# A change to a kernel

A Trainium2 kernel in raw Bass. Each change is traced through the code before it is run; then its result is given, and at the end why.

## The kernel

This version passes the check below. Parts that the changes do not touch are left out, as marked.

~~~python
from contextlib import ExitStack
import concourse.bass as bass
from concourse import mybir
F32 = mybir.dt.float32
BF16 = mybir.dt.bfloat16
F32R = mybir.dt.float32r
I32 = mybir.dt.int32
ALU = mybir.AluOpType
ACT = mybir.ActivationFunctionType
AX = mybir.AxisListType
P = 128
D = 256
DC = D // P
B = 2
S = 512
M = 1024
T = B * S
NT = T // P
QT = S // P
CT = B * M
NCT = CT // P
CH = 512
# ... lines 23 to 32 left out
HG = 2
KT = M // P
PARTS = 2
PROD = 3
HALF_P = P // HG
SHIFT_ROWS = 2
SQ = 32
KQ_BUFS = 4
# ... lines 41 to 82 left out
LN_HOLDS = {3: 8, 4: 16}
MIX_BANKS = {"r": (0, 1), "v0": (2, 3), "k1": (6, 7), "v1": (4, 5, 2, 3)}
SECOND_TOKENS_AT, SECOND_BANKS = 3, 2
GATHERED_HOLDS = 19
# ... lines 87 to 94 left out
PBUFS = 4
KCHUNKS = PREP0[4]
PREP_BANKS = (2, 3, 4, 5)
# ... lines 98 to 110 left out
def schedule(l):
# ... lines 112 to 123 left out
    def turn(kind, *what):
# ... lines 125 to 145 left out
        before, last_in[k] = last_in[k], ring
# ... lines 147 to 203 left out
E_MOE, F_MOE = 8, 1024
FM = F_MOE // P
CAP = 176
SUB = CAP // 2
OVER = (T - 1) // CAP
SLOT_ROWS = -(-(E_MOE + OVER) * CAP // P) * P
UP_PER_BANK = CH // CAP
MOE_BUFS = 3
F_GLU = 1024
NF = F_GLU // P
GC = F_GLU
UP_FS = GC // (2 * DC * P)
UP_CHUNKS = NF // UP_FS
# ... lines 217 to 224 left out
GLU_CHUNKS = W3_FIRST + W3_CHUNKS
SCAN_EACH = -(-GLU_CHUNKS // E_MOE)
# ... lines 227 to 238 left out
def build(nc, io):
    with ExitStack() as ctx:
# ... lines 241 to 246 left out
        value_bank = ctx.enter_context(nc.psum_tensor("value_bank", [P, CH], F32))
        bank = [st_bank[:, i, :] for i in range(len(SCORE_BANKS))] + [max_bank[:, i, :] for i in range(2 * HG)] + [value_bank[:, :]]
# ... lines 249 to 253 left out
        slot_out = nc.dram_tensor("slot_out", [SLOT_ROWS, D], F32).ap()
        x = sb("x", [P, NT, D])
        xn = sb("xn", [P, NT, D])
        xnT = sb("xnT", [P, DC, T])
        with nc.sbuf_tensor("ctxT", [P, DC, CT], F32) as ctxT:
# ... lines 259 to 261 left out
        scan_bits = ctxT[:, 1, GC:2 * GC].bitcast(I32)
        ident = sb("ident", [P, P])
        identb = sb("identb", [P, P], BF16)
        onesf = sb("onesf", [P, P])
        onesb = sb("onesb", [P, P], BF16)
        zero_row = sb("zero_row", [P, D // 2])
        before = sb("before", [P, P], BF16)
# ... lines 269 to 284 left out
        class Region:
            def __init__(self, at=0):
                self.at = at
            def take(self, shape, dt=F32):
                n = 1
                for s in shape:
                    n *= s
                words = n if dt in (F32, F32R, I32) else (n + 1) // 2
                ap = arena[:, self.at:self.at + words]
                self.at += words
                assert self.at <= ARENA, self.at
                if dt != F32:
                    ap = ap.bitcast(dt)
                if len(shape) == 2:
                    ap = ap.rearrange("p (a b) -> p a b", a=shape[0])
                elif len(shape) == 3:
                    ap = ap.rearrange("p (a b c) -> p a b c", a=shape[0], b=shape[1])
                elif len(shape) == 4:
                    ap = ap.rearrange("p (a b c d) -> p a b c d", a=shape[0], b=shape[1], c=shape[2])
                return ap
# ... lines 305 to 322 left out
        consts_ready, tanh_ready = sem("consts_ready"), sem("tanh_ready")
# ... lines 324 to 328 left out
        sum_ready, sum_mm, flag_ready = sem("sum_ready"), sem("sum_mm"), sem("flag_ready")
# ... lines 330 to 341 left out
        kq_ld, shift_ld = ([sem(f"{n}{i}") for i in range(KQ_BUFS)] for n in ("kq_ld", "shift_ld"))
        ones_rows = sem("ones_rows")
        max_mm, max_red, max_fin, max_tr, max_lo = (sem(n) for n in ("max_mm", "max_red", "max_fin", "max_tr", "max_lo"))
        st_mm, exp_ready, pv_mm, pv_done = sem("st_mm"), sem("exp_ready"), sem("pv_mm"), sem("pv_done")
# ... lines 346 to 352 left out
        onehot_ready, rank_mm, slots_ready, scattered, over_ready = (sem(n) for n in (
            "onehot_ready", "rank_mm", "slots_ready", "scattered", "over_ready"))
        units_done, gathered = sem("units_done"), [sem(f"gathered{b}") for b in range(B)]
        unit_w = [sem(f"unit_w{i}") for i in range(MOE_BUFS)]
        unit_x = [sem(f"unit_x{i}") for i in range(2)]
        unit_tr, unit_xT, unit_up, unit_hid, unit_down, unit_y = (sem(n) for n in (
            "unit_tr", "unit_xT", "unit_up", "unit_hid", "unit_down", "unit_y"))
        unit_yT, unit_turn, over_yT, over_turn = (sem(n) for n in ("unit_yT", "unit_turn", "over_yT", "over_turn"))
        unit_st = [sem(f"unit_st{i}") for i in range(2)]
        over_w, over_tr, over_xT, over_up, over_hid, over_down, over_y, over_st = (sem(n) for n in (
            "over_w", "over_tr", "over_xT", "over_up", "over_hid", "over_down", "over_y", "over_st"))
        glu_raw = [sem(f"glu_raw{i}") for i in range(GLU_RAW)]
        scan_done, tokens_split, gated_high = sem("scan_done"), sem("tokens_split"), sem("gated_high")
# ... lines 366 to 414 left out
        low_flags = sb("low_flags", [1, 2], I32)
        KQ_AT = 2 * NF * CH
# ... lines 417 to 434 left out
        mw1 = [r.take([DC, F_MOE]) for _ in range(MOE_BUFS)]
        mw2 = [r.take([FM, D]) for _ in range(MOE_BUFS)]
        small_at = r.at
        unit_in = Region(KQ_AT - 2 * D).take([E_MOE, 2, D])
        assert KQ_AT - 2 * D + E_MOE * 2 * D <= KQ_AT + (KQ_BUFS - 1) * M + CH
        r = Region()
        unit_inT = [r.take([DC, CAP]) for _ in range(2)]
        hid = [r.take([FM, CAP]) for _ in range(2)]
        unit_out = [r.take([2, D]) for _ in range(2)]
        unit_outT = [r.take([DC, CAP]) for _ in range(2)]
# ... lines 445 to 450 stand in the diff
        lgm, lgz, idx2 = r.take([NT, 1]), r.take([NT, 1]), r.take([NT, 1])
        gate_tok, rank_tok, base_tok, over_tok, is_over = (r.take([NT]) for _ in range(5))
        first_best, den, unit_base, over_base, counts = (r.take([E_MOE]) for _ in range(5))
        sums = [r.take([2 * E_MOE]) for _ in range(4)]
        over_n, over_end = sums[0][:, E_MOE:], sums[3][:, E_MOE:]
        assert E_MOE == 2 ** 3
        onehot_b = r.take([NT, E_MOE], BF16)
        limits = r.take([OVER, E_MOE])
        low_sum = r.take([1])
        over_cmp, over_f = r.take([OVER, E_MOE]), r.take([OVER + 2])
# ... lines 461 to 466 stand in the diff
        assert r.at >= after_att
        g_raw = [r.take([GC]) for _ in range(GLU_RAW)]
        gsc = r.take([4, NF])
# ... lines 470 to 472 left out
        assert r.at <= TAIL_AT
        r = Region(after_att)
# ... lines 475 to 504 left out
            def link(self, ins):
                self.n += 1
                ins.then_inc(self.s, 1)
                self.eng.wait_ge(self.s, self.n)
        def bc(ap, shape):
            return ap.to_broadcast(shape)
        def by_row(prod):
            return prod.rearrange("p j e -> p (j e)").rearrange("p (e j) -> p e j", j=WIN)
        def expert_part(eng, e, part):
            i, half = e % MOE_BUFS, part % 2
            if part < 2:
                eng.dma_start(mw1[i][:, half], io["w1"][e][half * P:(half + 1) * P, :]).then_inc(unit_w[i], 16)
            else:
                fs = slice(half * FM // 2, (half + 1) * FM // 2)
                eng.dma_start(mw2[i][:, fs], io["w2"][e].rearrange("(c p) n -> p c n", p=P)[:, fs]).then_inc(unit_w[i], 16)
# ... lines 520 to 532 left out
        def _(sp):
            def ld(dst, src, s):
                sp.dma_start(dst, src).then_inc(s, 16)
# ... lines 536 to 577 left out
            sp.wait_ge(flag_ready, 1)
# ... lines 579 to 616 left out
            def load_rows(l, g, dst, src, cols):
                H, dh, _ = ATT[l]
                gi, h0 = GROUP0[l] + g, (g % (H // HG)) * HG
                for i in range(HG):
                    head = src[(h0 + i) * dh:(h0 + i + 1) * dh, :, cols].rearrange("d c t -> (d c) t")
                    at = i * HALF_P + SHIFT_ROWS
                    sp.dma_start(dst[at:at + PROD * dh].bitcast(F32), head).then_inc(kq_ld[gi % KQ_BUFS], 16)
            def keys_load(l, g):
                gi, b = GROUP0[l] + g, g // (ATT[l][0] // HG)
                if l == 2 and g < KQ_BUFS:
                    sp.wait_ge(kq_clear, GROUP0[l] + l + (0 if g else KQ_BUFS))
                elif g < KQ_BUFS:
                    sp.wait_ge(kq_clear, cleared(l, g) if g else cleared(l, 0) - 1)
                else:
                    sp.wait_ge(st_mm, HG * KT * (gi - KQ_BUFS + 1))
                load_rows(l, g, Kc[gi % KQ_BUFS], kparts[l], slice(b * M, (b + 1) * M))
            def first_queries(l):
# ... lines 634 to 636 left out
                for h in range(HG):
                    for c in range(PARTS):
                        at = h * HALF_P + SHIFT_ROWS + c
                        sp.dma_start(Qc[0][at:at + PROD * (dh - 1) + 1:PROD].bitcast(F32), qph[k % 2][0][h * dh:(h + 1) * dh].bitcast(F32)).then_inc(kq_ld[0], 16)
            def queries_load(l, g):
# ... lines 642 to 644 left out
                else:
                    sp.wait_ge(st_mm, HG * KT * (gi - KQ_BUFS + 1))
# ... lines 647 to 649 left out
            def shift_load(l, g):
                gi = GROUP0[l] + g
                sp.wait_ge(max_lo, gi + 1)
                for i in range(SHIFT_ROWS):
                    sp.dma_start(Qc[gi % KQ_BUFS][i:i + HALF_P + 1:HALF_P].bitcast(F32).rearrange("h (q n) -> h q n", q=QT),
                                 shp[gi % 2][i][0:HG * QT].bitcast(F32)).then_inc(shift_ld[gi % KQ_BUFS], 16)
            def keys_stored(l):
                for i in range(PBUFS):
                    sp.wait_ge(prep_st[i], 16 * PARTS * (PREP0[l + 1] // PBUFS))
# ... lines 659 to 661 left out
            def attention_loads(l):
# ... lines 663 to 670 left out
                for g in range(ng):
                    if g + 1 < ng:
                        shift_load(l, g + 1)
                    if g + KQ_BUFS < ng:
                        keys_load(l, g + KQ_BUFS)
                        queries_load(l, g + KQ_BUFS)
            def unit_rows(dram, n):
                return dram[n * CAP:(n + 1) * CAP, :].rearrange("(s p) d -> p s d", p=SUB)
            def moe_loads():
                sp.wait_ge(slots_zeroed, 32)
                sp.wait_ge(scattered, 16 * NT)
                for e in range(1, E_MOE):
                    ld(unit_in[0:SUB, e], unit_rows(slot_in, e), unit_x[min(e - 1, 1)])
                for e in range(E_MOE):
# ... lines 685 to 702 stand in the diff
                with sp.If(over):
                    units_stored()
                    for j in range(OVER):
                        if j:
                            sp.wait_ge(over_y, j)
                        e = sp.value_load(over_i[0:1, j:j + 1], min_val=0, max_val=E_MOE - 1)
                        sp.dma_start(mw1[0], io["w1"][bass.ds(e, 1)].rearrange("o (c p) n -> p (o c) n", p=P)).then_inc(over_w, 16)
                        sp.dma_start(mw2[0], io["w2"][bass.ds(e, 1)].rearrange("o (c p) n -> p (o c) n", p=P)).then_inc(over_w, 16)
                        sp.dma_start(unit_in[0:SUB, 0], unit_rows(slot_in, E_MOE + j)).then_inc(over_w, 16)
                        sp.wait_ge(over_y, j + 1)
# ... lines 713 to 718 stand in the diff
                    glu_chunk_load(sp, n)
            def mix_loads():
                sp.wait_ge(x_ready, 6 * NT)
# ... lines 722 to 730 left out
            for slots in (slot_in, slot_out):
                sp.dma_start(slots.rearrange("(p a) d -> p (a d)", p=P).rearrange("p (k d) -> p k d", d=D // 2),
                             bc(zero_row[:].unsqueeze(1), [P, SLOT_ROWS // P * 2, D // 2])).then_inc(slots_zeroed, 16)
# ... lines 734 to 743 left out
        def _(pool):
            ch = Chain(pool, chain_pool)
            ch.link(pool.memset(ident[:], 0.0))
            ch.link(pool.affine_select(out=ident[:], in_=ident[:], compare_op=ALU.not_equal, fill=1.0, base=0,
                                       pattern=[[-1, P]], channel_multiplier=1))
            pool.tensor_copy(identb[:], ident[:]).then_inc(consts_ready, 1)
            pool.memset(onesf[:], 1.0).then_inc(consts_ready, 1)
            pool.iota(a_iref, pattern=[[0, NT * H0], [1, NK]], base=LEFT, channel_multiplier=0).then_inc(consts_ready, 1)
            pool.iota(a_ipos[:, 0:NT * WIN], pattern=[[0, B], [P, QT], [1, WIN]], base=-BACK, channel_multiplier=1).then_inc(consts_ready, 1)
            pool.iota(a_ipos[:, NT * WIN:], pattern=[[0, B], [P, QT]], base=0, channel_multiplier=1).then_inc(consts_ready, 1)
# ... lines 754 to 762 left out
            pool.wait_ge(consts_ready, 5)
            ch.link(pool.memset(onesb[:], 1.0))
            pool.affine_select(out=before[:], in_=onesb[:], compare_op=ALU.is_gt, fill=0.0, base=0,
                               pattern=[[1, P]], channel_multiplier=-1).then_inc(consts_ready, 1)
# ... lines 767 to 769 left out
            for n in range(2 * NT):
# ... lines 771 to 774 left out
                if n < NT:
                    pool.wait_ge(q0_ready, t // 2 + 1)
                    pool.tensor_tensor(a_prod[n % 2], a_win[n % NWIN], bc(a_q0[:, t, :].unsqueeze(1), [P, WIN, D]), ALU.mult).then_inc(prod_ready, 1)
                else:
                    pool.wait_ge(attw_ready, t + 1)
                    pool.tensor_tensor(by_row(a_prod[n % 2]).rearrange("p (h d) j -> p j h d", h=H0), a_win[n % NWIN].rearrange("p j (h d) -> p j h d", h=H0),
                                       bc(a_A[t % 3].rearrange("p h j -> p j h").unsqueeze(3), [P, WIN, H0, HD0]), ALU.mult).then_inc(prod_ready, 1)
            def shift_rows(l, g, shifts, contexts):
# ... lines 783 to 786 left out
                pool.wait_ge(st_mm, HG * KT * (gi - KQ_BUFS + 1))
# ... lines 788 to 793 left out
            def queries_zero(l, g):
                pool.memset(Qc[(GROUP0[l] + g) % KQ_BUFS].bitcast(F32), 0.0).then_inc(kq_clear, 1)
            def attention(l):
                shifts, contexts = GROUP0[l], 0
                for step in schedule(l):
                    if step[0] == "shift":
                        gi = GROUP0[l] + step[1]
                        pool.wait_ge(max_tr, gi + 1)
                        if gi >= 2:
                            pool.wait_ge(shift_ld[(gi - 2) % KQ_BUFS], 16 * SHIFT_ROWS * ((gi - 2) // KQ_BUFS + 1))
# ... lines 804 to 810 left out
                    elif step[0] == "normal" and step[1] < NGROUPS[l] - 1:
                        _, g, read = step
                        n, dh = (GROUP0[l] + g) // 2, ATT[l][1]
                        b, h0 = g // (ATT[l][0] // HG), (g % (ATT[l][0] // HG) - 1) * HG
                        pool.wait_ge(exp_ready, RING0[l] + read)
# ... lines 816 to 819 left out
                        pool.tensor_tensor(dst, sums[:, :, :, 0:dh], bc(rsum_p.unsqueeze(3), [P, QT, 2 * HG, dh]), ALU.mult).then_inc(norm_ready, 1)
# ... lines 821 to 827 left out
            for l in ATT:
# ... lines 829 to 831 left out
                if l == 2:
                    for h in range(2):
                        for f in range(NF):
                            pool.wait_ge(gated_high, h * NF + f + 1)
                            pool.tensor_tensor(g_a[0][1][:, f, :], g_tmp[f % 2], g_a[0][0][:, f, :].bitcast(F32), ALU.subtract).then_inc(act_split, 1)
                    pool.wait_ge(glu_mm, BLOCKS + NF)
# ... lines 838 to 845 stand in the diff
                    for t in range(NT):
                        pool.indirect_dma_start(slot_in, bass.IndirectOffsetOnAxis(slot_i[:, t:t + 1], 0), xn[:, t, :], None).then_inc(scattered, 16)
                    pool.wait_ge(unit_xT, E_MOE)
                    for g in range(1, KQ_BUFS):
                        keys_minus_ones(2, g)
                    for g in range(KQ_BUFS):
                        queries_zero(2, g)
                    pool.wait_ge(scan_done, GLU_CHUNKS)
                    keys_minus_ones(2, 0).then_inc(kq_clear, 1)
                    pool.wait_ge(units_done, 1)
                    for t in range(NT):
                        pool.indirect_dma_start(xn[:, t, :], None, slot_out, bass.IndirectOffsetOnAxis(slot_i[:, t:t + 1], 0)).then_inc(gathered[t // QT], 16)
        @block.scalar
        def _(act):
# ... lines 860 to 870 left out
            def kv0_store(n):
                b, i = KV_SEQ[n] // KT, KV_SEQ[n] % KT
                act.wait_ge(kv0_ready, n + 1)
                src = a_kv0[n % 4]
                act.dma_start(kv_table[b, BACK + i * P:BACK + (i + 1) * P, :], src).then_inc(table_written[n % 4], 16)
                if i == KT - 1:
                    act.dma_start(kv_table[b, 0:BACK, :], src[P - BACK:P]).then_inc(table_written[n % 4], 16)
# ... lines 878 to 893 left out
            def row_weights(t):
# ... lines 895 to 897 left out
                act.activation(a_W[:, t], a_W[:, t], ACT.Relu, scale=-1.0, bias=onesf[:, 0:1]).then_inc(w_ready, 1)
# ... lines 899 to 940 left out
            def prepare(k):
# ... lines 942 to 947 left out
                src, dst = bank[PREP_BANKS[k % 4]][0:n, :], a_parts[k % PBUFS][0:n, 0]
# ... lines 949 to 986 left out
            def q_store(l, k, i):
# ... lines 988 to 991 left out
                act.dma_start(rows[:, PARTS:] if i else rows[:, 0:PARTS],
                              bc(qph[k % 2][i][0:n].bitcast(F32).unsqueeze(1), [n, copies, CH])).then_inc(qp_st[k % 2], 16)
            def first_rests(l):
# ... lines 995 to 997 left out
                for h in range(HG):
                    at = h * HALF_P + SHIFT_ROWS + PARTS
                    act.dma_start(Qc[0][at:at + PROD * (dh - 1) + 1:PROD].bitcast(F32), qph[k % 2][1][h * dh:(h + 1) * dh].bitcast(F32)).then_inc(kq_ld[0], 16)
# ... lines 1001 to 1012 left out
            def clipped(b, c, gates):
                act.wait_ge(rk_mm, 4 * b + c + 1)
                act.activation(kact[:, c, b * CH:(b + 1) * CH], gates, ACT.Relu).then_inc(rk_relu, 1)
# ... lines 1016 to 1092 left out
            act.wait_ge(lg_exp_in, 1)
            act.activation(lge, lgs, ACT.Exp).then_inc(lg_exp, 1)
            act.wait_ge(prepv_mm, NCT + 2)
            for l in (2, 3):
# ... lines 1097 to 1109 stand in the diff
                        act.wait_ge(scan_done, n - GLU_RAW + 1)
                    act.dma_start(scan_buf[n % GLU_RAW], io["glu_w"][n]).then_inc(glu_raw[n % GLU_RAW], 16)
            scan_loads(0, 1)
            for e in range(E_MOE):
                hidden(e, unit_up, unit_hid, unit_down)
                scan_loads(1 + e * SCAN_EACH, 1 + (e + 1) * SCAN_EACH)
            act.wait_ge(over_ready, 1)
# ... lines 1117 to 1123 stand in the diff
            for a in range(2 * BLOCKS):
                h, layer, f = a // BLOCKS, a // NF % 3, a % NF
                if (h, layer, f) == (0, 0, SECOND_TOKENS_AT):
                    ln_evac(5, [1], SECOND_BANKS)
# ... lines 1128 to 1141 left out
            for g in range(KQ_BUFS):
                if g:
                    act.activation(Kc[g], bc(onesf[:, 0:1], [P, M]), ACT.Copy, scale=-1.0)
                act.activation(Qc[g], bc(zero_row[:, 0:1], [P, CH]), ACT.Copy).then_inc(kq_clear, 1)
# ... lines 1146 to 1165 left out
        def _(pe):
            def hold_clock(n, b):
                for _ in range(n):
                    pe.matmul(bank[b], identb[:], bc(identb[:].unsqueeze(1), [P, CH // P, P]), start=True, stop=True)
            def transposes(src, dst_sem, base, width, ready, ready0, batches=range(B)):
                n, ec = min(P, width), max(1, width // P)
                for t in (b * QT + q for b in batches for q in range(QT)):
                    if ready is not None:
                        pe.wait_ge(ready, ready0 + t + 1)
# ... lines 1175 to 1216 left out
            pe.wait_ge(consts_ready, 1)
            hold_clock(CTX_HOLD, 3)
            pe.wait_ge(consts_ready, 2)
# ... lines 1220 to 1228 left out
            pe.wait_ge(sum_ready, 1)
            pe.matmul(bank[3][:, 0:B], onesf[:], a_mpart, start=True, stop=True).then_inc(sum_mm, 1)
# ... lines 1231 to 1325 left out
            def attention(l):
# ... lines 1327 to 1392 left out
                def values(g, m, ready):
# ... lines 1394 to 1399 left out
                    for i in range(2):
                        for hh in range(HG):
                            tiles = prob[(sl + i) % PROBS][:, hh, :].rearrange("p (j a q) -> p a j q", a=2, q=P)
                            for a in range(2):
                                at = (a * HG + hh) * 32
# ... lines 1405 to 1522 left out
            pe.wait_ge(onehot_ready, 1)
            pe.wait_ge(consts_ready, 6)
# ... lines 1525 to 1528 left out
            pe.matmul(bank[4][:, 0:NT * E_MOE], onesb[:], hots, start=True, stop=True).then_inc(rank_mm, 1)
            hold_clock(UNIT_HOLD, 2)
            for t in range(NT):
                pe.wait_ge(onehot_ready, 2 + t)
# ... lines 1533 to 1566 stand in the diff
                pe.wait_ge(yT, n + 1)
                if n:
                    pe.wait_ge(y, n)
                for i in range(2):
                    for c in range(DC):
                        ins = pe.transpose(bank[7][0:SUB, i * D + c * P:i * D + (c + 1) * P], unit_outT[n % 2][:, c, i * SUB:(i + 1) * SUB], ident[:])
                ins.then_inc(done, 1)
            pe.wait_ge(prepv_evac, NCT + 2)
            for e in range(E_MOE):
                pe.wait_ge(unit_w[e % MOE_BUFS], 64 * (e // MOE_BUFS + 1))
                unit_up_products(e, e % MOE_BUFS, unit_up, unit_hid, unit_xT)
                if e:
                    unit_turn_back(e - 1, unit_yT, unit_turn, unit_y)
                    if e + 1 < E_MOE:
                        pe.wait_ge(unit_x[1], 16 * (E_MOE - 2))
                        unit_transposes(e + 1, unit_in[:, e + 1], unit_tr, unit_xT)
# ... lines 1583 to 1607 stand in the diff
                    pairs = [(0, 0), (0, 1)] + [(1, 0)] * low_weights
                    for i, (a, b) in enumerate(pairs):
                        stationary, moving = (weights[a], tokens[b]) if weights_stay else (tokens[b], weights[a])
                        ins = pe.matmul(out, stationary, moving, start=(first and i == 0), stop=(last and i == len(pairs) - 1))
                    return ins
                for n, c in enumerate(GLU_ORDER):
# ... lines 1614 to 1617 left out
                    wbuf = g_w[glu_buffer(n)]
                    if c < UP_CHUNKS:
                        pe.wait_ge(tokens_split, (h + 1) * DC)
                        for i in range(UP_FS):
# ... lines 1622 to 1627 left out
                            for j in range(2):
                                for k in range(DC):
                                    at = (j * DC + k) * UP_FS * P + i * P
# ... lines 1631 to 1633 left out
                    else:
# ... lines 1635 to 1640 left out
                        src = g_a[(layer - 1) % 2]
# ... lines 1642 to 1699 left out
        def _(dve):
# ... lines 1701 to 1713 left out
            def normalise_batch(stage, b):
                dve.wait_ge(var_ready, B * stage + b + 1)
                dve.wait_ge(rstd_ready, B * stage + b + 1)
                for t in range(b * QT, (b + 1) * QT):
                    dve.tensor_scalar(xn[:, t, :], x[:, t, :], mv[:, t, 0:1], rstd[:, t:t + 1], ALU.subtract, ALU.mult).then_inc(xn_ready, 1)
# ... lines 1719 to 1819 left out
            def general(col, tiles, use):
# ... lines 1821 to 1824 left out
                for t in tiles:
                    def link(ins):
                        gen_links[0] += 1
                        ins.then_inc(gen_chain, 1)
                        dve.wait_ge(gen_chain, gen_links[0])
                    link(dve.tensor_copy(a_gpos, a_pos[:, t, :]))
                    first = gen_links[0]
                    with dve.Fori(1, M // WIN) as s:
                        done = [0]
# ... lines 1834 to 1881 left out
            def turn(n, uncovered):
# ... lines 1883 to 2017 left out
            def clear_sums():
                dve.memset(bank[7], 0.0).then_inc(pv_done, 1)
                for i in range(2):
                    ins = dve.memset(mxg[i][:, HG * QT:], 0.0)
                ch.link(ins)
# ... lines 2023 to 2041 left out
            def attention(l, steps):
                H, dh, _ = ATT[l]
                n = min(P, EW[l])
                def reduce_pair(u):
# ... lines 2046 to 2050 left out
                    dve.tensor_reduce(mxh[gi % 2][:, qt:qt + QT + 1:QT, half], max_pair[(p + FIRST_PAIR[l]) % len(max_pair)], AX.X, ALU.max).then_inc(max_red, 1)
                    if p % PAIRS == PAIRS - 1:
# ... lines 2053 to 2055 left out
                        dve.tensor_reduce(mxg[gi % 2][:, 0:HG * QT], mxh[gi % 2], AX.X, ALU.max).then_inc(max_fin, 1)
# ... lines 2057 to 2062 left out
                def normalise_context(g, place):
# ... lines 2064 to 2071 left out
                    dve.tensor_tensor(dst, turned[:, :, :, 0:dh], bc(rsum.unsqueeze(3), [P, QT, 2 * HG, dh]), ALU.mult).then_inc(norm_ready, 1)
# ... lines 2073 to 2138 left out
            dve.tensor_tensor(lgs, lgs, bc(lgm, [P, NT, E_MOE]), ALU.subtract).then_inc(lg_exp_in, 1)
# ... lines 2140 to 2142 left out
            dve.tensor_tensor(onehot_b, pick, bc(idx2, [P, NT, E_MOE]), ALU.is_equal).then_inc(onehot_ready, 1)
            ch.link(dve.tensor_tensor(chosen, pick, bc(idx2, [P, NT, E_MOE]), ALU.is_equal))
            dve.tensor_scalar(base_tok, idx2, -float(CAP), float(CAP * E_MOE), ALU.mult, ALU.add)
            dve.wait_ge(rank_mm, 1)
# ... lines 2147 to 2149 left out
            ch.link(dve.tensor_reduce(counts, bank[4][:, 0:NT * E_MOE].rearrange("p (t e) -> p e t", t=NT), AX.X, ALU.add))
            dve.tensor_tensor(place, base_tok, rank_tok, ALU.add).then_inc(slots_ready, 1)
            ch.link(dve.tensor_tensor(over_cmp, bc(counts.unsqueeze(1), [P, OVER, E_MOE]), limits, ALU.is_gt))
            ch.link(dve.tensor_reduce(over_n, over_cmp.rearrange("p k e -> p e k"), AX.X, ALU.add))
            for i in range(3):
                src = sums[i][:, E_MOE - 2 ** i:2 * E_MOE - 2 ** i]
                ch.link(dve.tensor_tensor(sums[i + 1][:, E_MOE:], sums[i][:, E_MOE:], src, ALU.add))
            ch.link(dve.scalar_tensor_tensor(over_base, over_end, float(E_MOE - 1), over_n, ALU.add, ALU.subtract))
            ch.link(dve.tensor_tensor(pick, chosen, bc(over_base.unsqueeze(1), [P, NT, E_MOE]), ALU.mult))
            ch.link(dve.tensor_reduce(over_tok, pick, AX.X, ALU.add))
# ... lines 2160 to 2166 stand in the diff
            ch.link(dve.tensor_reduce(lgz, lge, AX.X, ALU.add))
            ch.link(dve.reciprocal(lgz, lgz))
            ch.link(dve.tensor_tensor(lge, lge, bc(lgz, [P, NT, E_MOE]), ALU.mult))
# ... lines 2170 to 2175 stand in the diff
            ch.link(dve.reciprocal(den, den))
            ch.link(dve.tensor_tensor(gate, mskd, bc(den.unsqueeze(1), [P, NT, E_MOE]), ALU.mult))
            ch.link(dve.tensor_reduce(gate_tok, gate, AX.X, ALU.add))
            dve.tensor_scalar(gate_tok, gate_tok, float(T), tgf[:, 1:2], ALU.mult, ALU.mult).then_inc(gate_ready, 1)
            for j in range(OVER):
                ins = dve.tensor_scalar(over_cmp[:, j], over_end, j + 0.5, None, ALU.is_lt)
            ch.link(ins)
            ch.link(dve.tensor_reduce(over_f[:, 0:OVER], over_cmp, AX.X, ALU.add))
            ch.link(dve.tensor_scalar(over_f[:, 0:OVER], over_f[:, 0:OVER], float(E_MOE - 1), None, ALU.min))
# ... lines 2185 to 2200 stand in the diff
            def scan(n):
                dve.wait_ge(glu_raw[n % GLU_RAW], 16 * (n // GLU_RAW + 1))
                chunk = scan_buf[n % GLU_RAW].bitcast(I32)
                if n == 0:
                    dve.tensor_copy(scan_bits, chunk).then_inc(scan_done, 1)
                else:
                    dve.wait_ge(scan_done, n)
                    dve.tensor_tensor(scan_bits, scan_bits, chunk, ALU.bitwise_or).then_inc(scan_done, 1)
            scan(0)
            for e in range(E_MOE + 1):
                if e:
                    if e - 1 >= 2:
                        dve.wait_ge(unit_st[(e - 1) % 2], 16 * ((e - 1) // 2))
                    copy_out(e - 1, unit_out[(e - 1) % 2], unit_turn, unit_y)
                if e + 1 < E_MOE:
                    copy_in(e + 1, unit_tr, unit_xT, unit_up)
                if e < E_MOE:
# ... lines 2218 to 2243 stand in the diff
                if t % QT == QT - 1:
                    tile_statistics(4, t)
                if t == QT - 1:
                    normalise_batch(4, 0)
            second_queries()
            second = schedule(2)
            first_done = second.index(("normalise", 0)) + 1
            last_context = next(i for i, step in enumerate(second) if step[:2] == ("normal", NGROUPS[2] - 1)) + 1
            assert first_done < last_context
            attention(2, second[:first_done])
            def split(src, hi, lo):
                ch.link(dve.tensor_copy(hi, src))
                return dve.tensor_tensor(lo, src, hi.bitcast(F32), ALU.subtract)
# ... lines 2257 to 2276 left out
            def add_glu(h):
                for q in range(QT):
# ... lines 2279 to 2281 left out
                    dve.scalar_tensor_tensor(x[:, t, :], xn[:, t, :], tgf[:, 2:3], x[:, t, :], ALU.mult, ALU.add).then_inc(x_ready, 1)
# ... lines 2283 to 2349 left out
def kernel(**inputs):
# ... lines 2351 to 2358 left out
    up = _np.stack([a["L2_ffn_w1_w"].T, a["L2_ffn_w2_w"].T]).reshape(2, DC, P, UP_CHUNKS, UP_FS * P).transpose(3, 2, 0, 1, 4)
    hidden = [a[f"L2_ffn_h{i}_w"].T.reshape(NF, P, NF, P).transpose(2, 1, 0, 3) for i in (1, 2)]
# ... lines 2361 to 2389 left out
~~~

## The check

Each version is built for the chip and then run in the instruction-level simulator with its race detector on. The run must end, and the outputs must be finite and agree with the reference within bounds. A version can fail by a data race, a semaphore race, a deadlock, NaN or inf, wrong values, a read of memory that it has not written, or a refusal by the build. The simulator fills memory that was never written with NaN and refuses most reads of bytes that still belong to an earlier tile. The race detector takes semaphore waits and drains, with what follows from them, as order. Queue order serves between TensorE's matmuls and transposes, except in the row-tile case below; on another engine it does not order a compute instruction's write after an earlier compute instruction's read, whatever the distance. It also counts as data races, when nothing orders them, two engines on one PSUM bank and 32-partition quadrant, reads included; two matmuls from different row tiles of one tiling mode into one bank and quadrant; and two Pool instructions in which different Q7 cores both read or both write the same 16 partitions, the cores being counted from each operand's start partition. A wait on an engine's compute instruction covers its earlier compute instructions. Most reads of SBUF or PSUM bytes last written under another tensor's name are refused, padding included.

## Change 1, to the kernel above

~~~diff
--- before.py
+++ after.py
@@ -445,6 +445,9 @@
         hots_at = r.at
         first_hots = r.take([NT, CAP])
         assert r.at <= KQ_AT - 2 * D
+        r = Region(hots_at)
+        turned_hots = r.take([2, T])
+        assert r.at <= KQ_AT - 2 * D
         r = Region(small_at)
         wg, bg = r.take([DC, E_MOE]), r.take([E_MOE])
         lgs, lge, mskd, gate, pick = (r.take([NT, E_MOE]) for _ in range(5))
@@ -461,6 +464,7 @@
         slot_i = r.take([NT], I32)
         place, chosen = r.take([NT]), r.take([NT, E_MOE])
         row_i, row_f = r.take([CAP], I32), r.take([CAP])
+        last_i, last_f = r.take([2], I32), r.take([2])
         over_i = r.take([OVER + 2], I32)
         assert r.at <= TAIL_AT
         r = Region(GLU_WORDS)
@@ -685,18 +689,14 @@
                     if e + MOE_BUFS < E_MOE:
                         sp.wait_ge(unit_down, e + 1)
                         expert_load(sp, e + MOE_BUFS)
-                    if e == E_MOE - 1:
-                        sp.wait_ge(over_ready, 1)
-                        over, no_over = (sp.value_load(over_i[0:1, OVER + i:OVER + i + 1], min_val=0, max_val=1) for i in range(2))
-                        keys_stored(2)
-                        for g in range(1, KQ_BUFS):
-                            keys_load(2, g)
-                    sp.wait_ge(unit_y, e + 1)
-                    sp.dma_start(unit_rows(slot_out, e), unit_out[e % 2][0:SUB]).then_inc(unit_st[e % 2], 16)
-                keys_load(2, 0)
+                    if e < E_MOE - 1:
+                        sp.wait_ge(unit_y, e + 1)
+                        sp.dma_start(unit_rows(slot_out, e), unit_out[e % 2][0:SUB]).then_inc(unit_st[e % 2], 16)
+                sp.wait_ge(over_ready, 1)
+                over, no_over = (sp.value_load(over_i[0:1, OVER + i:OVER + i + 1], min_val=0, max_val=1) for i in range(2))
                 def units_stored():
                     for i in range(2):
-                        sp.wait_ge(unit_st[i], 16 * E_MOE // 2)
+                        sp.wait_ge(unit_st[i], 16 * ((E_MOE - i) // 2))
                 with sp.If(no_over):
                     units_stored()
                     sp.sem_inc(units_done, 1)
@@ -713,6 +713,10 @@
                         sp.dma_start(unit_rows(slot_out, E_MOE + j), unit_out[0][0:SUB]).then_inc(over_st, 16)
                         sp.wait_ge(over_st, 16 * (j + 1))
                     sp.sem_inc(units_done, 1)
+                keys_stored(2)
+                sp.wait_ge(gathered[0], 16 * QT)
+                for g in (*range(1, KQ_BUFS), 0):
+                    keys_load(2, g)
             def glu_loads():
                 for n in range(GLU_RAW, len(GLU_ORDER)):
                     sp.wait_ge(glu_split, n - GLU_RAW + 1)
@@ -838,8 +842,10 @@
                     keys_minus_ones(3, 0).then_inc(kq_clear, 1)
                 if l == 1:
                     pool.iota(row_i, pattern=[[1, CAP]], base=0, channel_multiplier=0).then_inc(consts_ready, 1)
-                    pool.wait_ge(consts_ready, 7)
+                    pool.iota(last_i, pattern=[[SUB, 2]], base=(E_MOE - 1) * CAP, channel_multiplier=1).then_inc(consts_ready, 1)
+                    pool.wait_ge(consts_ready, 8)
                     pool.tensor_copy(row_f, row_i).then_inc(consts_ready, 1)
+                    pool.tensor_copy(last_f, last_i).then_inc(consts_ready, 1)
                     pool.wait_ge(slots_zeroed, 32)
                     pool.wait_ge(xn_ready, XN0[3] + NT)
                     pool.wait_ge(slots_ready, 2)
@@ -1097,13 +1103,13 @@
                 ins = act.activation(bias_rows[:, l - 2], bank[3][:, (l - 2) * D:(l - 1) * D], ACT.Copy, scale=tgx[:, l:l + 1])
             ins.then_inc(prepv_evac, 1)
             ups = FM // UP_PER_BANK
-            def hidden(n, up, ready, down):
+            def hidden(n, up, ready, down, banks=4):
                 for i in range(ups):
                     act.wait_ge(up, n * ups + i + 1)
                     if n >= 2 and i == 0:
                         act.wait_ge(down, n - 1)
                     act.activation(hid[n % 2][:, i * UP_PER_BANK:(i + 1) * UP_PER_BANK, :],
-                                   bank[i % 4][:, 0:UP_PER_BANK * CAP].rearrange("p (f s) -> p f s", s=CAP), ACT.Relu).then_inc(ready, 1)
+                                   bank[i % banks][:, 0:UP_PER_BANK * CAP].rearrange("p (f s) -> p f s", s=CAP), ACT.Relu).then_inc(ready, 1)
             def scan_loads(first, last):
                 for n in range(first, min(last, GLU_CHUNKS)):
                     if n >= GLU_RAW:
@@ -1117,7 +1123,7 @@
             over = act.value_load(over_i[0:1, OVER:OVER + 1], min_val=0, max_val=1)
             with act.If(over):
                 for j in range(OVER):
-                    hidden(j, over_up, over_hid, over_down)
+                    hidden(j, over_up, over_hid, over_down, 2)
             attention(2)
             act.activation(exp_ready_table[:], onesf[0:1, 0:1], ACT.Silu)
             act.wait_ge(glu_ld, 16 * 5)
@@ -1533,34 +1539,41 @@
                 for c in range(DC):
                     ins = pe.matmul(bank[c][:, 0:CAP], xn[:, t, c * P:(c + 1) * P], first_hots[:, t, :], start=(t == 0), stop=(t == NT - 1))
             ins.then_inc(unit_tr, 1)
+            pe.wait_ge(slots_ready, 1)
+            for t in range(NT):
+                ins = pe.transpose(bank[6 + t // QT][0:SUB, t % QT * P:(t % QT + 1) * P], bc(place[:, t:t + 1], [P, SUB]), ident[:])
+                if t % QT == QT - 1:
+                    ins.then_inc(rank_mm, 1)
             pe.wait_ge(mask_ready, 1)
             pe.matmul(bank[5][:, 0:NT * E_MOE], onesf[:], mskd.rearrange("p t e -> p (t e)"), start=True, stop=True).then_inc(den_mm, 1)
             ups = FM // UP_PER_BANK
-            def unit_transposes(n, src, done, read):
+            def unit_transposes(n, src, done, read, o=bank[6]):
                 if n:
                     pe.wait_ge(read, n)
                 for c in range(DC):
                     for i in range(2):
-                        ins = pe.transpose(bank[6][:, c * CAP + i * SUB:c * CAP + (i + 1) * SUB], src[0:SUB, i, c * P:(c + 1) * P], ident[0:SUB, 0:SUB])
+                        ins = pe.transpose(o[:, c * CAP + i * SUB:c * CAP + (i + 1) * SUB], src[0:SUB, i, c * P:(c + 1) * P], ident[0:SUB, 0:SUB])
                 ins.then_inc(done, 1)
-            def unit_up_products(n, wbuf, up, ready, xT):
+            def unit_up_products(n, wbuf, up, ready, xT, banks=4):
                 pe.wait_ge(xT, n + 1)
                 for f in range(FM):
                     i = f // UP_PER_BANK
                     if f % UP_PER_BANK == 0 and n:
                         pe.wait_ge(ready, (n - 1) * ups + i + 1)
+                    if f % UP_PER_BANK == 0 and i >= banks:
+                        pe.wait_ge(ready, n * ups + i - banks + 1)
                     for c in range(DC):
-                        ins = pe.matmul(bank[i % 4][:, f % UP_PER_BANK * CAP:(f % UP_PER_BANK + 1) * CAP], mw1[wbuf][:, c, f * P:(f + 1) * P],
+                        ins = pe.matmul(bank[i % banks][:, f % UP_PER_BANK * CAP:(f % UP_PER_BANK + 1) * CAP], mw1[wbuf][:, c, f * P:(f + 1) * P],
                                         unit_inT[n % 2][:, c, :], start=(c == 0), stop=(c == DC - 1))
                     if f % UP_PER_BANK == UP_PER_BANK - 1:
                         ins.then_inc(up, 1)
-            def unit_down_products(n, wbuf, ready, down, yT):
+            def unit_down_products(n, wbuf, ready, down, yT, banks=(4, 5)):
                 pe.wait_ge(ready, (n + 1) * ups)
                 if n >= 2:
                     pe.wait_ge(yT, n - 1)
                 for c in range(DC):
                     for f in range(FM):
-                        ins = pe.matmul(bank[4 + n % 2][:, c * CAP:(c + 1) * CAP], mw2[wbuf][:, f, c * P:(c + 1) * P], hid[n % 2][:, f, :],
+                        ins = pe.matmul(bank[banks[n % 2]][:, c * CAP:(c + 1) * CAP], mw2[wbuf][:, f, c * P:(c + 1) * P], hid[n % 2][:, f, :],
                                         start=(f == 0), stop=(f == FM - 1))
                 ins.then_inc(down, 1)
             def unit_turn_back(n, yT, done, y):
@@ -1583,25 +1596,32 @@
                 unit_down_products(e, e % MOE_BUFS, unit_hid, unit_down, unit_yT)
                 if e == 0:
                     pe.wait_ge(gate_ready, 1)
+                    pe.wait_ge(onehot_ready, 1 + NT + B)
                     pe.wait_ge(unit_x[0], 16)
                     unit_transposes(1, unit_in[:, 1], unit_tr, unit_xT)
+            pe.wait_ge(sum_ready, 4)
+            pe.matmul(bank[2][0:1, 0:1], onesf[:, 0:1], low_sum, start=True, stop=True).then_inc(sum_mm, 1)
             unit_turn_back(E_MOE - 1, unit_yT, unit_turn, unit_y)
+            def last_expert(b):
+                for t in range(b * QT, (b + 1) * QT):
+                    for i in range(2):
+                        ins = pe.matmul(bank[3 + t // 2][:, t % 2 * D:(t % 2 + 1) * D], turned_hots[0:SUB, i, t * P:(t + 1) * P],
+                                        unit_out[(E_MOE - 1) % 2][0:SUB, i, :], start=(i == 0), stop=(i == 1))
+                    ins.then_inc(unit_turn, 1)
+            pe.wait_ge(unit_y, E_MOE)
+            last_expert(0)
             pe.wait_ge(over_ready, 1)
             over = pe.value_load(over_i[0:1, OVER:OVER + 1], min_val=0, max_val=1)
             with pe.If(over):
                 pe.wait_ge(unit_y, E_MOE)
                 for j in range(OVER):
                     pe.wait_ge(over_w, 48 * (j + 1))
-                    unit_transposes(j, unit_in[:, 0], over_tr, over_xT)
-                    unit_up_products(j, 0, over_up, over_hid, over_xT)
-                    unit_down_products(j, 0, over_hid, over_down, over_yT)
+                    unit_transposes(j, unit_in[:, 0], over_tr, over_xT, bank[2])
+                    unit_up_products(j, 0, over_up, over_hid, over_xT, 2)
+                    unit_down_products(j, 0, over_hid, over_down, over_yT, (2, 2))
                     unit_turn_back(j, over_yT, over_turn, over_y)
-            pe.wait_ge(sum_ready, 4)
-            pe.matmul(bank[6][0:1, 0:1], onesf[:, 0:1], low_sum, start=True, stop=True).then_inc(sum_mm, 1)
             pe.wait_ge(flag_ready, 3)
-            hold_clock(LN_HOLDS[4], 2)
-            pe.wait_ge(gathered[0], 16 * QT)
-            hold_clock(GATHERED_HOLDS, 2)
+            last_expert(1)
             attention(2)
             def gated_unit(low_weights):
                 def split_products(out, weights, tokens, weights_stay, first, last):
@@ -2160,7 +2180,7 @@
             ch.link(dve.scalar_tensor_tensor(over_tok, over_tok, float(CAP), base_tok, ALU.mult, ALU.subtract))
             ch.link(dve.scalar_tensor_tensor(over_tok, rank_tok, CAP - 0.5, over_tok, ALU.is_gt, ALU.mult))
             dve.tensor_tensor(slot_i, place, over_tok, ALU.add).then_inc(slots_ready, 1)
-            dve.wait_ge(consts_ready, 8)
+            dve.wait_ge(consts_ready, 10)
             for t in range(NT):
                 dve.tensor_scalar(first_hots[:, t, :], row_f, place[:, t:t + 1], None, ALU.is_equal).then_inc(onehot_ready, 1)
             dve.wait_ge(lg_exp, 1)
@@ -2170,6 +2190,11 @@
             dve.tensor_tensor(mskd, chosen, lge, ALU.mult).then_inc(mask_ready, 1)
             dve.wait_ge(unit_tr, 1)
             dve.tensor_copy(unit_inT[0], st_bank[:, 0:DC, 0:CAP]).then_inc(unit_xT, 1)
+            for c in range(B):
+                dve.wait_ge(rank_mm, 2 + c)
+                for i in range(2):
+                    ins = dve.tensor_scalar(turned_hots[0:SUB, i, c * CH:(c + 1) * CH], bank[6 + c][0:SUB, :], last_f[0:SUB, i:i + 1], None, ALU.is_equal)
+                ins.then_inc(onehot_ready, 1)
             dve.wait_ge(den_mm, 1)
             ch.link(dve.tensor_reduce(den, bank[5][:, 0:NT * E_MOE].rearrange("p (t e) -> p e t", t=NT), AX.X, ALU.add))
             ch.link(dve.tensor_scalar(den, den, 1e-6, None, ALU.add))
@@ -2185,16 +2210,16 @@
             ch.link(dve.tensor_scalar(over_f[:, OVER:OVER + 1], over_end[:, E_MOE - 1:E_MOE], 0.5, None, ALU.is_gt))
             ch.link(dve.tensor_scalar(over_f[:, OVER + 1:OVER + 2], over_end[:, E_MOE - 1:E_MOE], 0.5, None, ALU.is_lt))
             dve.tensor_copy(over_i, over_f).then_inc(over_ready, 1)
-            def copy_in(n, tr, xT, up):
+            def copy_in(n, tr, xT, up, src=bank[6]):
                 dve.wait_ge(tr, n + 1)
                 if n >= 2:
                     dve.wait_ge(up, (n - 1) * (FM // UP_PER_BANK))
-                dve.tensor_copy(unit_inT[n % 2], bank[6][:, 0:DC * CAP].rearrange("p (c s) -> p c s", c=DC)).then_inc(xT, 1)
-            def copy_returned(n, down, yT, turn):
+                dve.tensor_copy(unit_inT[n % 2], src[:, 0:DC * CAP].rearrange("p (c s) -> p c s", c=DC)).then_inc(xT, 1)
+            def copy_returned(n, down, yT, turn, banks=(4, 5)):
                 dve.wait_ge(down, n + 1)
                 if n >= 2:
                     dve.wait_ge(turn, n - 1)
-                dve.tensor_copy(unit_outT[n % 2], bank[4 + n % 2][:, 0:DC * CAP].rearrange("p (c s) -> p c s", c=DC)).then_inc(yT, 1)
+                dve.tensor_copy(unit_outT[n % 2], bank[banks[n % 2]][:, 0:DC * CAP].rearrange("p (c s) -> p c s", c=DC)).then_inc(yT, 1)
             def copy_out(n, out, turn, y):
                 dve.wait_ge(turn, n + 1)
                 dve.tensor_copy(out[0:SUB], bank[7][0:SUB].rearrange("p (i d) -> p i d", i=2)).then_inc(y, 1)
@@ -2218,26 +2243,30 @@
                     copy_returned(e, unit_down, unit_yT, unit_turn)
                     for n in range(1 + e * SCAN_EACH, min(1 + (e + 1) * SCAN_EACH, GLU_CHUNKS)):
                         scan(n)
+                    if e == E_MOE - 2:
+                        assert 1 + (e + 1) * SCAN_EACH >= GLU_CHUNKS
+                        dve.wait_ge(scan_done, GLU_CHUNKS)
+                        ch.link(dve.tensor_scalar(scan_bits, scan_bits, BF16_REST, None, ALU.bitwise_and))
+                        dve.tensor_reduce(low_sum, scan_bits, AX.X, ALU.max).then_inc(sum_ready, 1)
+            dve.wait_ge(sum_mm, 3)
+            dve.tensor_scalar(low_flags[:, 0:1], bank[2][0:1, 0:1], 0.5, None, ALU.is_gt).then_inc(flag_ready, 1)
+            dve.tensor_scalar(low_flags[:, 1:2], bank[2][0:1, 0:1], 0.5, None, ALU.is_lt).then_inc(flag_ready, 1)
             dve.wait_ge(over_ready, 1)
             over = dve.value_load(over_i[0:1, OVER:OVER + 1], min_val=0, max_val=1)
             with dve.If(over):
-                for i in range(2):
-                    dve.wait_ge(unit_st[i], 16 * E_MOE // 2)
+                dve.wait_ge(unit_st[0], 16 * E_MOE // 2)
                 for j in range(OVER):
-                    copy_in(j, over_tr, over_xT, over_up)
-                    copy_returned(j, over_down, over_yT, over_turn)
+                    copy_in(j, over_tr, over_xT, over_up, bank[2])
+                    copy_returned(j, over_down, over_yT, over_turn, (2, 2))
                     if j:
                         dve.wait_ge(over_st, 16 * j)
                     copy_out(j, unit_out[0], over_turn, over_y)
-            dve.wait_ge(scan_done, GLU_CHUNKS)
-            ch.link(dve.tensor_scalar(scan_bits, scan_bits, BF16_REST, None, ALU.bitwise_and))
-            dve.tensor_reduce(low_sum, scan_bits, AX.X, ALU.max).then_inc(sum_ready, 1)
-            dve.wait_ge(sum_mm, 3)
-            dve.tensor_scalar(low_flags[:, 0:1], bank[6][0:1, 0:1], 0.5, None, ALU.is_gt).then_inc(flag_ready, 1)
-            dve.tensor_scalar(low_flags[:, 1:2], bank[6][0:1, 0:1], 0.5, None, ALU.is_lt).then_inc(flag_ready, 1)
             clear_sums()
             for t in range(NT):
-                dve.wait_ge(gathered[t // QT], 16 * QT)
+                if t % 2 == 0:
+                    dve.wait_ge(gathered[t // QT], 16 * QT)
+                    dve.wait_ge(unit_turn, E_MOE + t + 2)
+                    ch.link(dve.tensor_tensor(xn[:, t:t + 2, :], xn[:, t:t + 2, :], bank[3 + t // 2].rearrange("p (j d) -> p j d", j=2), ALU.add))
                 dve.scalar_tensor_tensor(x[:, t, :], xn[:, t, :], gate_tok[:, t:t + 1], x[:, t, :], ALU.mult, ALU.add).then_inc(x_ready, 1)
                 if t % QT:
                     tile_statistics(4, t - 1)
~~~

### Trace

1. Hunks in order.
- Arena: `turned_hots` [2, T] at `hots_at`, over `first_hots`.
- `last_i`, `last_f`, two words each, before `over_i`.
- SP: expert 7 is no longer stored to `slot_out`. The `unit_st` totals change. Layer 2 key loads move behind `gathered[0]`.
- Pool: one more iota and one more copy on `consts_ready`.
- ACT: `hidden` gains `banks`, 2 in the overflow branch.
- PE: transposes of `place` into banks 6 and 7; the low-weight sum moves to bank 2 ahead of the overflow branch; `last_expert` fills banks 3 to 6; overflow work goes to banks 0, 1, 2, 7; clock holds and a `gathered[0]` wait go.
- DVE: builds `turned_hots`, reduces the scan inside e == 6, reads flags from bank 2, and adds banks 3 to 6 to `xn`.

2. Space. `unit_inT` 704, `hid` 2816, `unit_out` 1024 and `unit_outT` 704 words give `hots_at` = 5248. Adding 2048 gives 7296, against KQ_AT - 2*D = 8192 - 512 = 7680, so the assert holds and `unit_in` at 7680 stays clear. The overwrite of `first_hots` follows `dve.wait_ge(unit_tr, 1)`, raised by the last matmul that reads it. The four words elsewhere are small growth.

3. Constants. Pool raises `consts_ready` to 6 in the prologue, to 7 and 8 with the two iotas, waits for 8, then copies to 9 and 10. DVE waits for 10, so `row_f` and `last_f` are both covered. `last_i` holds 1232 + 88*i + p, matching `unit_rows`, whose row is s*88 + p. All these Pool writes start at partition 0.

4. Transposes of `place`. Input [128, 88] by step 0, output `bank[6 + t // QT][0:88, 128 columns]`: t = 0 at bank 6 column 0, t = 3 at bank 6 column 384, t = 4 at bank 7, t = 7 at bank 7 column 384. `slots_ready` 1 is on the instruction that writes `place`. `rank_mm` goes 1, 2, 3 and DVE waits 2 + c. Each DVE compare has one PSUM tensor, a [88, 1] SBUF scalar and an SBUF output, which is legal. DVE's own earlier uses of the banks precede `slots_ready`. Possible ACT reads of banks 6 and 7 lie in omitted lines.

5. Does a later PE write overtake that compare? `onehot_ready` ends at 1 + 8 + 2 = 11; PE waits `1 + NT + B` before `unit_transposes(1, ...)` enters bank 6, and bank 7 is first used at e = 1. Ordered.

6. Scan at e == 6. The assert needs 1 + 7*SCAN_EACH >= GLU_CHUNKS. Chunk constants are partly omitted; the visible shapes suggest 4 + 16 + 2 = 22, with SCAN_EACH 3, giving 22 >= 22. ACT issues those loads after `hidden(6)`, which needs PE products that precede the new `sum_ready` wait. DVE's `copy_in(7)` also precedes the reduction. PE waits `sum_ready` 4 after expert 7's down products. No cycle appears.

7. Bank 2 for the sum: the last reader is ACT's `hidden(7)` at i = 2, and PE has waited `unit_hid` 32. DVE reads after `sum_mm` 3. Without overflow, PE then uses banks 7, 3 and 4, and `flag_ready` 3 stands before `last_expert(1)`.

8. Stores. Experts 0 to 6 give even 4 and odd 3 stores. `units_stored` asks 16*((8 - i)//2) = 64 and 48. At DVE e = 8, `copy_out(7)` asks `unit_st[1]` >= 48, the store of expert 5. No one waits for a missing increment.

9. `last_expert`. PE waits `unit_y` 8, so `unit_out[1]` is written and copies from banks 4, 5, 6 are done; bank 3's ACT read is covered by `unit_hid`. Operands [88, 128] and [88, 256] are F32. At t = 1 `start=True` clears the bank's bits, but t = 0's two-matmul group is finished, so its data stays. Empty slots hold zeros through Relu, so no NaN is multiplied.

10. DVE adds. `unit_turn` reaches 8, then 12, then 16. Waits at t = 0, 2, 4, 6 are 10, 12, 14, 16, each meaning a whole bank is written. PE has moved to another bank by then. The link orders the `xn` add before its use. For expert 7 tokens the gather reads rows 1232 to 1407 of `slot_out`, which no unit writes now; `slots_zeroed` 32 precedes on Pool. Zero plus the selected row is the right value.

11. SP keys. Pool clears keys before the gather, waits `units_done`, which SP raises before waiting `gathered[0]` 64 = 4*16. No cycle; `keys_load` keeps its `kq_clear` wait.

12. Overflow branch, bank 2. Does PE's `unit_transposes(0, ..., bank[2])` follow DVE's flag reads of `bank[2][0:1, 0:1]`? PE's waits are `unit_y` 8, `over_ready` and `over_w` 48. `unit_y` 8 comes from `copy_out(7)`, before the flag reads. SP's loads need only stores up to expert 6. `flag_ready` 3 comes after the branch. Nothing orders them: a race on bank 2, quadrant 0, whenever the branch runs. The PSUM page of the Trainium skill warns that such a pair collides by bank and quadrant.

13. Same condition, values. `place` is base plus rank before the `over_tok` correction. A token of expert 6 with rank 176 has place 1056 + 176 = 1232, which equals `last_f` row 0, so it would also receive expert 7's row. Expert 7's own overflow starts at 1408 and matches nothing. So this is wrong only if expert 6 overflows.

14. Is the branch taken? Mean load is 1024/8 = 128 against CAP 176. The inputs are not printed; `If(no_over)` is the other path. At an even spread overflow would be unusual.

15. Within overflow the rest holds: up products at i = 2 wait `over_hid` 1; down into bank 2 follows `over_xT`; j = 1's transposes follow turn-back's `over_yT` wait.

16. Attention(2) after PE's removed `gathered[0]` wait: DVE still reads banks 5 and 6 at t = 4 and 6, after batch 0 is normalised. Which banks PE's batch 0 transposes and query products take is in omitted lines.

17. Weighing. The ordinary path closes in every printed line. The bank 2 race and the `place` collision need an overflowing expert, and the race would be met first. With loads under 176 neither is reached. The riskiest new access on the ordinary path is DVE's read of banks 3 to 6, closed by `dve.wait_ge(unit_turn, E_MOE + t + 2)`. The forecast is a pass with real doubt, a data race being the alternative.

Verdict before the run: it passes the check (chance of passing: 56 in 100).

### Result

The version failed with a data race.

~~~text
RaceCondition: Single-core race (core 0)
WRITE(value_bank) without proper synchronization with prior op READ(value_bank) which is DVE instruction #571, but this WRITE is only synchronized with DVE instructions through #570.
Prior Instruction I-15348 : DVE TensorCopy wait:S[unit_turn]>=8 out=[dt.float32@arena_set+4032:[[31744, 88], [1, 512]]] in=[dt.float32@value_bank_set:[[512, 88], [1, 512]]]  update:S[unit_y]++1
Current Instruction I-15406 : DVE Memset out=[dt.float32@value_bank_set:[[512, 128], [1, 512]]] mode=Const constant=0  update:S[pv_done]++1
~~~

## Trying a fix

The message names two DVE instructions on value_bank, which is `bank[7]`. The earlier, #571, is `copy_out(7)`: it waits for unit_turn 8, reads 88 partitions and raises unit_y. The later is the memset in `clear_sums()`, covered only through #570. DVE queue order does not order a write after a read. The old `ch.link` on `scan_bits` stood between them; the change moved it to e == 6, before `copy_out(7)`. PE raises the third `sum_mm` before waiting for unit_y 8, so that wait does not cover the copy either. A DVE wait for `flag_ready` 3, whose updates follow the copy, does. The lost link also covered the overflow branch's last `copy_out`; `over_y` at OVER must replace it there. Step 12's unordered bank 2 pair needs `flag_ready` 3 on PE inside the branch.

~~~diff
--- before.py
+++ after.py
@@ -1614,4 +1614,5 @@
             over = pe.value_load(over_i[0:1, OVER:OVER + 1], min_val=0, max_val=1)
             with pe.If(over):
+                pe.wait_ge(flag_ready, 3)
                 pe.wait_ge(unit_y, E_MOE)
                 for j in range(OVER):
@@ -2262,4 +2263,6 @@
                         dve.wait_ge(over_st, 16 * j)
                     copy_out(j, unit_out[0], over_turn, over_y)
+                dve.wait_ge(over_y, OVER)
+            dve.wait_ge(flag_ready, 3)
             clear_sums()
             for t in range(NT):
~~~

`flag_ready` 3 is raised by DVE after `copy_out(7)`, so the wait covers #571 before the memset. In the branch `over_y` reaches OVER exactly. PE's wait there closes no cycle, because `sum_mm` 3 precedes it on PE and the flags precede DVE's branch. No space changes. The remaining doubts are the `place` collision of step 13, if expert 6 overflows, and bank use by `attention(2)` in left-out lines, which this race may have hidden. Chance of passing: 66 in 100.

The patched version failed with a data race.

~~~text
RaceCondition: Single-core race (core 0)
READ(arena) without proper synchronization with prior op WRITE(arena) which is DVE instruction #575, but this READ is only synchronized with DVE instructions through #573.
Prior Instruction I-15411 : DVE Memset out=[dt.float32@arena_set+6184:[[31744, 128], [1, 24]]] mode=Const constant=0 
Current Instruction I-7839 :  PE Matmult out=[dt.float32@max_bank_set+1792:[[2048, 128], [1, 256]]] in=[dt.float32@arena_set+4032:[[31744, 88], [1, 256]], dt.float32@arena_set+6144:[[31744, 88], [1, 128]]] start_tensor_calc=True stop_tensor_calc=False tile_size=(128, 128) tile_position=(0, 0) 
~~~

### A second try, on top of the first

The first fault is gone: the run passed the `bank[7]` memset and met another fault that it had hidden. DVE #575 is the `mxg[0]` memset in `clear_sums()`, writing arena words 6184 to 6207 on 128 partitions. PE's matmul reads `unit_out[1]` at 4032 and `turned_hots` at 6144 to 6271. With `turned_hots` at 5248, 6144 is 5248 + 7 * 128, the i = 0 block of t = 7 in `last_expert(1)`. So the memset destroys data still needed. PE is ordered only through #573, the second flag write, by `flag_ready` 3; nothing holds DVE back. The change made `turned_hots` live this long. A repair must place `clear_sums()` after its last read. `last_expert(1)` ends with `unit_turn` at 8 + 8, so one DVE wait for `E_MOE + NT` covers both `mxg` memsets without moving a buffer.

~~~diff
--- before.py
+++ after.py
@@ -2265,4 +2265,5 @@
                 dve.wait_ge(over_y, OVER)
             dve.wait_ge(flag_ready, 3)
+            dve.wait_ge(unit_turn, E_MOE + NT)
             clear_sums()
             for t in range(NT):
~~~

`unit_turn` reaches exactly 16, and PE gets there after `flag_ready` 3 and its overflow branch, both of which DVE serves before this wait; nothing in `last_expert` needs a later DVE step, so no cycle appears. Later adds then find their counts met. The doubt left is step 16: banks 5 and 6 are read by DVE while PE may begin `attention(2)`, and early writes in left-out lines could also touch the arena words. Chance of passing: 66 in 100.

The patched version passed the check.

The pass confirms the waits on the path that ran; the patched version was not run on a chip. The patch cures both faults but over-orders: DVE's adds at t = 0, 2, 4 queue behind all of `last_expert(1)`, and the DVE wait for `flag_ready` is now redundant. "A repair must place `clear_sums()`" is too strong: only its `mxg` memset needs that. The branch waits stay unproven, and `place` still needs mending.

## Why change 1 failed

By the check's stated rule, queue order on DVE does not put a write after an earlier read; a wait or a drain must cover the read. Before the change, the scan link and `dve.wait_ge(sum_mm, 3)` both came after `copy_out(7)` and supplied it.

The second fault is between engines: a buffer laid over other arena words may stay live only while every writer of those words is held back. `first_hots` began at the same word, but its last reader raises `unit_tr` 1, long before `clear_sums()`; `turned_hots` is still read after `flag_ready` 3.

Harm on a chip from the first is unclear: the Trainium skill calls VectorE's queue strict FIFO and measures stale same-engine reads after writes, while the pair here is a write after a read. For the second, the skill's overview has the engines run in parallel, ordered through semaphores, so wrong `turned_hots` values are possible.

The trace in hindsight. No step visited `clear_sums()`. Step 1 records that DVE "reduces the scan inside e == 6", and steps 6 and 7 test that move only for the chunk count, deadlock and bank 2. What its old place had ordered was never listed. Step 5 followed bank 7 only to e = 1, and step 9 used `unit_y` 8 for PE without asking whether DVE waits for it before writing bank 7. The printed code and the check's rule showed the first fault.

Step 2 checked `turned_hots` against `unit_in` and `first_hots` only. It did not ask which other buffers share words 5248 to 7295 during its longer life; the place of `mxg` is in omitted lines, but the early memset is printed.

Step 17's claim that the ordinary path closes in every printed line is therefore false. Step 15's "the rest holds" is false too: in the failing version no wait stands between the overflow branch's last `copy_out`, which reads `bank[7]`, and the memset in `clear_sums()`. Steps 12 and 13 hold for the failing version, but step 13's "only if expert 6 overflows" is too narrow: an expert 5 token of rank 352 has place 880 + 352 = 1232 as well, and with enough tokens experts 2 to 4 reach it too. The patched version orders the flag reads before PE's overflow use of bank 2, but keeps the `place` collision; the passing run likely does not overflow.

To carry over. When a block holding a self-wait or a round trip through another engine is moved earlier, list the accesses between its new place and its old one, and check that each later access that conflicts with them, such as a PSUM memset after a copy, is still ordered by a wait or a drain. When a shared buffer is read later than before, check as well every write to its words that is not ordered after its last read.
